# Typed graph attention, linear attention mix and gated feed-forward on selected nodes

A Trainium2 kernel in raw Bass, and a series of changes to it. Each change is traced through the code, then its result is given.

The kernel runs in stages, the later ones as two printed blocks, over 25 tiles of 128 nodes and 33 blocks of 1536 edges, each edge block being three groups of four columns. The edge stage first scans the edges for attention scores: indirect DMAs gather key rows, the scalar engine builds a one-hot `ohT` from `dist`, the tensor engine spreads query rows and the vector engine multiplies and reduces into `scores`. It then weights gathered value rows into messages while a linear-attention mixer runs over the node tiles in the same loop through `bodies`. The last stage combines, normalises, gates and ranks the nodes and applies the feed-forward layer. One arena, `work`, is carved anew for each phase, and semaphores counted per group, per tile, per tile parity or per `Chain` order the reuse of its buffers.

## The inputs

The reference program's inputs, by name, type and shape:

~~~text
x: float32 [3125, 256]
src: int32 [50000]
dst: int32 [50000]
edge_attr_16: float32 [50000, 16]
edge_type_3: int32 [50000]
node_type_6: int32 [3125]
L0_gnn_Wk: float32 [6, 256, 256]
L0_gnn_bk: float32 [6, 256]
L0_gnn_Wq: float32 [6, 256, 256]
L0_gnn_bq: float32 [6, 256]
L0_gnn_Wv: float32 [6, 256, 256]
L0_gnn_bv: float32 [6, 256]
L0_gnn_relation_pri: float32 [3, 8]
L0_gnn_Wa: float32 [3, 32, 32]
L0_gnn_Wm: float32 [3, 32, 32]
L0_gnn_ln_g: float32 [256]
L0_gnn_ln_b: float32 [256]
L0_mix_Wqkv: float32 [768, 256]
L0_mix_ln1_g: float32 [256]
L0_mix_ln1_b: float32 [256]
L0_mix_W1: float32 [256, 256]
L0_mix_b1: float32 [256]
L0_mix_W2: float32 [256, 256]
L0_mix_b2: float32 [256]
L0_mix_ln2_g: float32 [256]
L0_mix_ln2_b: float32 [256]
L0_ffn_attention_mask: float32 [8, 1, 1, 128]
L0_ffn_wr: float32 [256, 1]
L0_ffn_br: float32 [1]
L0_ffn_w1: float32 [256, 1024]
L0_ffn_b1: float32 [1024]
L0_ffn_w2: float32 [1024, 256]
L0_ffn_b2: float32 [256]
~~~

## The kernel

This version passes the check below. Parts that the changes do not touch are left out, as marked.

~~~python
from contextlib import ExitStack
import numpy as np
import concourse.bass as bass
import concourse.mybir as mybir
F32 = mybir.dt.float32
I32 = mybir.dt.int32
BF16 = mybir.dt.bfloat16
ALU = mybir.AluOpType
ACT = mybir.ActivationFunctionType
AX = mybir.AxisListType.X
RMAX = bass.bass_isa.ReduceOp.max
RADD = bass.bass_isa.ReduceOp.add
ds = bass.ds
P = 128
N, D = 3125, 256
C = D // P
H, DK = 8, 32
NTY, ETY = 6, 3
NT = -(-N // P)
NP = NT * P
LAST = N - (NT - 1) * P
NS = (N + NTY * (P - 1)) // P
TW = (2 * ETY + 1) * D
E = 50000
EG = 4
GB = 3
EB = EG * GB
NB = -(-E // (P * EB))
ET = NB * EB
NG = ET // EG
WIN = 64
NPASS = -(-N // WIN)
ERAW = -(-ET // P)
F = 4 * D
FJ = F // P
KSEL = max(1, int(0.5 * N)) - 1
EPS_LN, EPS_ATTN = 1e-5, 1e-6
BIG = -3.0e38
def build(nc, a, out):
    def scratch(name, shape, dt=F32):
        return nc.dram_tensor(name, shape, dt, kind="Internal").ap()
# ... lines 42 to 47 left out
    with ExitStack() as ctx:
        def sb(name, shape, dt=F32):
            return ctx.enter_context(nc.sbuf_tensor(name, shape, dt))
        class Arena:
            def __init__(self, name, size):
                self.t, self.size, self.at = sb(name, [P, size]), size, 0
            def reset(self):
                self.at = 0
            def take(self, *shape):
                n = int(np.prod(shape))
                v = self.t[:, self.at:self.at + n]
                self.at += n
                assert self.at <= self.size, self.at
                if len(shape) == 2:
                    return v.rearrange("p (a b) -> p a b", b=shape[1])
                if len(shape) == 3:
                    return v.rearrange("p (a b c) -> p a b c", b=shape[1], c=shape[2])
                return v
# ... lines 66 to 70 left out
        ident = sb("ident", [P, P])
        ones = sb("ones", [P, P])
        wqkvT = sb("wqkvT", [P, C, 3 * D])
        w1T = sb("w1T", [P, C, D])
# ... lines 75 to 85 left out
        iota_p = sb("iota_p", [P, 1])
        iota_w = sb("iota_w", [P, WIN])
        nhalf = sb("nhalf", [P, NT])
        idx_k = sb("idx_k", [P, ET], I32)
        idx_v = sb("idx_v", [P, ET], I32)
        dstf = sb("dstf", [P, ET])
        typf = sb("typf", [P, ET])
        rel = sb("rel", [P, ET])
        base0 = sb("base0", [P, NG])
        base_f = sb("base_f", [P, NG])
        base_n = sb("base_n", [P, NG])
        base_i = sb("base_i", [P, NG], I32)
        bad = sb("bad", [P, 4])
        good = sb("good", [P, 1])
        eps = sb("eps", [P, 1])
        off = sb("off", [P, 1])
        npass_i = sb("npass_i", [P, 1], I32)
        kvd = sb("kvd", [P, C, 132])
        w_all = sb("w_all", [P, NT])
        sel = sb("sel", [P, NT])
        idxb = sb("idxb", [P, GB, EG], I32)
        wall = big.take(NTY, C, 3 * D)
        big.reset()
        sty = [big.take(ET, H) for _ in range(ETY)]
        big.reset()
        fw1 = big.take(C, F)
        fw2 = big.take(FJ, D)
# ... lines 113 to 117 left out
        valid = work.take(ET)
        iota_wi = work.take(WIN).bitcast(I32)
        iota_pi = work.take(1).bitcast(I32)
        perm_i = work.take(P).bitcast(I32)
# ... lines 122 to 156 left out
        smax, gmax, ssum, gsum = (sb(n, [P, ETY * H]) for n in ("smax", "gmax", "ssum", "gsum"))
        pos_i = sb("pos_i", [P, NT], I32)
        slot_ty = sb("slot_ty", [P, NS])
        slot_tyi = sb("slot_tyi", [P, NS], I32)
        from_i = sb("from_i", [P, NS], I32)
        to_i = sb("to_i", [P, NS], I32)
        idx_from = sb("idx_from", [P, 2], I32)
        idx_to = sb("idx_to", [P, 2], I32)
        bias6 = sb("bias6", [NTY, 3 * D])
        gath = work.take(EB, D)
        qwin = work.take(GB, D)
        dst_b = work.take(GB, EG * P).bitcast(I32)
        dist = work.take(GB, EG * P)
        ohT = work.take(GB, EG * P)
        prod = work.take(2, 2 * D)
        part = work.take(2, 2 * H)
        work.reset()
        gath2 = work.take(EB, D)
        onehot = [work.take(EG, WIN) for _ in range(GB)]
        msgs = [work.take(EG, D) for _ in range(GB)]
        qmin = work.take(D)
        qexp = work.take(D)
        qf = work.take(D)
        tx = work.take(D)
        x1 = work.take(D)
        hT = work.take(D)
        x2m = work.take(D)
        xa = work.take(D)
        xT2 = work.take(2 * D)
        den = work.take(H)
        sts, mvs, sd, rss = work.take(2, 6), work.take(2, 2), work.take(2), work.take(2)
        work.reset()
        ga = work.take(2, D)
        gb = work.take(2, D)
        xo = work.take(2, D)
        x3 = work.take(2, D)
        st3, mv3, rs3 = work.take(2, 6), work.take(2, 2), work.take(2, 2)
        st4, mv4, rs4 = work.take(2, 6), work.take(2, 2), work.take(2, 2)
        gate = work.take(2, 2)
        w_t = work.take(P)
        xo2 = work.take(D)
        fh = work.take(2, F)
        yb = work.take(2, D)
        rank = work.take(2, 2)
# ... lines 201 to 205 left out
        ps = [ctx.enter_context(nc.psum_tensor(f"ps{i}", [P, 512], F32)) for i in range(8)]
        stage_sems, stage_no, settled = [], [0], [None]
        def sem(name):
            stage_sems.append(nc.alloc_semaphore(name=f"s{stage_no[0]}_{name}"))
            return stage_sems[-1]
        def pair(name):
            return [sem(f"{name}0"), sem(f"{name}1")]
        def new_stage():
# ... lines 214 to 216 left out
            stage_sems.clear()
            stage_no[0] += 1
            settled[0] = sem("settled")
        def settle(eng):
            eng.sem_inc(settled[0], 1)
        class Tile:
            def __init__(self, i, k, n):
                self.i, self.k, self.n, self.t = i, k, n, 2 * i + k
            def at(self, d):
                j = self.k + d
                v = Tile(self.i + j // 2, j % 2, self.n)
                return None if isinstance(v.t, int) and not 0 <= v.t < self.n else v
        def over(eng, n, body, lead=0, lag=0):
            for t in range(2):
                body(Tile(0, t, n))
            end = (n - 1) // 2
            with eng.Fori(1, end) as i:
                body(Tile(i, 0, n))
                body(Tile(i, 1, n))
            for t in range(2 * end, n):
                body(Tile(t // 2, t % 2, n))
        def seen(eng, event, tile, unit=1):
            if tile is not None:
                eng.wait_ge(event[tile.k], unit * (tile.i + 1))
        def seen_all(eng, event, n, unit=1):
            seen(eng, event, Tile((n - 1) // 2, (n - 1) % 2, n), unit)
            seen(eng, event, Tile((n - 2) // 2, (n - 2) % 2, n), unit)
        class Chain:
            def __init__(self, eng, s):
                self.eng, self.s, self.base, self.n, self.start, self.per = eng, s, 0, 0, 0, None
            def __call__(self, ins):
                ins.then_inc(self.s, 1)
                self.n += 1
                self.eng.wait_ge(self.s, self.base + self.n)
            def turn(self, t, per):
                self.base, self.n, self.per = self.start + t * per, 0, per
            def close(self, runs):
# ... lines 254 to 256 left out
            def straight(self):
                self.start = self.base + self.n
                self.base, self.n = self.start, 0
        def chunks(v):
            return v.rearrange("p (c n) -> p c n", c=C)
        def grouped(v):
            return v.rearrange("p (g k) -> p g k", k=EG)
# ... lines 264 to 287 left out
        with nc.Block() as block:
# ... lines 289 to 323 left out
                def spread(dst, src, n):
                    sp.dma_start(dst, src.to_broadcast([P, n])).then_inc(s_vec, 16)
# ... lines 326 to 423 left out
                def body(t):
                    load(t.at(1))
                    store(t.at(-2))
# ... lines 427 to 444 left out
                def body(t):
                    front(t.at(1))
                    seen(act, acc_done, t.at(-2))
                    seen(act, k_ps, t)
                    act.activation(vf[t.k][:, :, 0:P], chunks(ps[4 + t.k][:, 0:D]), ACT.Copy).then_inc(v_done[t.k], 1)
                    seen(act, kf_done, t.at(-2))
                    seen(act, min_done, t)
                    act.activation(kexp[:, t.k, :], kmin[:, t.k, :], ACT.Exp).then_inc(exp_done[t.k], 1)
# ... lines 453 to 486 left out
            def _(pe):
# ... lines 488 to 492 left out
                pe.matmul(ps[7][:, 0:NTY * NT], tri, flat, start=True, stop=True)
                pe.matmul(ps[7][:, 256:256 + NTY * NT], ones[:, :], flat, start=True, stop=True).then_inc(s_tysum, 1)
                pe.wait_ge(s_rawf, 1)
                for j in range(3):
# ... lines 497 to 524 left out
                def body(t):
                    front(t.at(1))
                    seen(pe, xT_done, t)
                    seen(pe, kf_done, t.at(-2))
                    seen(pe, v_done, t.at(-2))
                    for j in range(2):
                        for ch in range(C):
                            ins = pe.matmul(ps[2 + 2 * j + t.k][:, 0:D], xT_s[:, t.k, ch * P:(ch + 1) * P],
                                            wqkvT[:, ch, (1 + j) * D:(2 + j) * D], start=(ch == 0), stop=(ch == C - 1))
                    ins.then_inc(k_ps[t.k], 1)
                    back(t.at(-1))
                front(Tile(0, 0, NT))
                over(pe, NT, body)
                back(Tile((NT - 1) // 2, 0, NT), LAST)
                pe.matmul(ps[6][:, 0:2 * 129], zero[:, 0:P], zero[:, 0:2 * 129], start=False, stop=True).then_inc(s_closed, 1)
                pe.wait_ge(s_permf, 1)
                pe.transpose(ps[7][:, 0:NS], perm_f[0:NS, :], ident[0:NS, 0:NS]).then_inc(s_permT, 1)
# ... lines 542 to 590 left out
            def _(dve):
# ... lines 592 to 665 left out
                def front(t):
# ... lines 667 to 669 left out
                    dve.tensor_scalar(row, row, mv_all[:, ds(t.t, 1), 0:1].rearrange("p a b -> p (a b)"),
                                      rstd_all[:, ds(t.t, 1)], ALU.subtract, ALU.mult).then_inc(xn_done[t.k], 1)
                def back(t):
                    if t is None:
# ... lines 674 to 678 left out
                def body(t):
                    front(t.at(1))
                    seen(dve, k_ps, t)
                    seen(dve, exp_done, t.at(-2))
                    dve.tensor_scalar(kmin[:, t.k, :], ps[2 + t.k][:, 0:D], 0.0, None, ALU.min).then_inc(min_done[t.k], 1)
                    back(t.at(-1))
# ... lines 685 to 739 left out
        pool_turn = sem("pool_turn")
        win_in, dstb_in, dist_done, oh_done, oh2, msg_done, agg_ps, agg_add = (
            [sem(f"{n}{g}") for g in range(GB)] for n in ("window", "targets", "distance", "onehotT", "onehot", "message",
                                                          "agg_ps", "agg_added"))
# ... lines 744 to 746 left out
        s_fw = sem("ffn_weights_in")
        m_xa, m_T, m_Tc, m_q, m_h, m_min, m_exp, m_gelu, m_kf, m_t, m_y, m_var, m_sd, m_x1, m_x1k, m_fin, m_tx = (
            sem(n) for n in ("mix_xn", "mix_T", "mix_Tc", "mix_q", "mix_h", "mix_min", "mix_exp", "mix_gelu", "mix_kf",
                             "mix_t", "mix_y", "mix_var", "mix_sd", "mix_x1", "mix_x1_kept", "mix_fin", "mix_tx"))
        def passes(eng, first, again):
            n = eng.value_load(npass_i[0:1, 0:1], min_val=1, max_val=NPASS)
            first()
            with eng.If(n > 1):
                with eng.Fori(1, n) as r:
                    again(r)
            return n
        def once(eng, event, t):
            if not (isinstance(t, int) and t < 0):
                eng.wait_ge(event, t + 1)
        def bodies(eng, body):
            for b in range(3):
                body(b, True)
            with eng.Fori(3, NT) as b:
                body(b, True)
            for b in range(NT, NT + 3):
                body(b, True)
            with eng.Fori(NT + 3, NB) as b:
                body(b, False)
        def tile_of(b, back):
            t = b - back
            return None if isinstance(t, int) and not 0 <= t < NT else t
        with nc.Block() as block:
            @block.sync
            def _(sp):
                def scan_pass(r):
                    sp.wait_ge(e1_base, r + 1)
                    settle(sp)
                    with sp.Fori(0, NB) as b:
                        i = r * NB + b
                        for g in range(GB):
                            at = sp.value_load(base_i[0:1, ds(b * GB + g, 1)], min_val=0, max_val=NP - WIN)
                            sp.wait_ge(oh_done[g], i + 1)
                            settle(sp)
                            sp.dma_start(dst_b[0:WIN, g, :],
                                         dst_d.rearrange("(g k) c -> g (k c)", k=EG)[ds(b * GB + g, 1), :]
                                         .to_broadcast([WIN, EG * P])).then_inc(dstb_in[g], 16)
                            sp.wait_ge(q_done[2 * g + 1], i + 1)
                            settle(sp)
                            sp.dma_start(qwin[0:WIN, g, :], tab_d[ds(at, WIN), 2 * ETY * D:TW]).then_inc(win_in[g], 16)
                passes(sp, lambda: scan_pass(0), scan_pass)
                sp.wait_ge(s_alpha, 1)
# ... lines 793 to 796 left out
            def _(pool):
                def gathers(index, idx_sem, got, dst, free):
                    def scan_pass(r):
                        with pool.Fori(0, NB) as b:
                            i = r * NB + b
                            for g in range(GB):
                                for s in sorted({free(EG * g + k) for k in range(EG)}, key=lambda s: s[0]):
                                    pool.wait_ge(s[1], i + 1)
                                settle(pool)
                                pool.tensor_copy(idxb[:, g, :], index[:, ds(b * EB + g * EG, EG)]).then_inc(idx_sem[g], 1)
                                pool.wait_ge(idx_sem[g], i + 1)
                                pool.sem_inc(pool_turn, 1)
                                for k in range(EG):
                                    pool.indirect_dma_start(dst[:, EG * g + k, :], None, table,
                                                            bass.IndirectOffsetOnAxis(ap=idxb[:, g, k:k + 1], axis=0)
                                                            ).then_inc(got[EG * g + k], 16)
                    return passes(pool, lambda: scan_pass(0), scan_pass)
                table = tab_d[0:N, :].rearrange("n (s d) -> (n s) d", d=D)
# ... lines 815 to 818 left out
                pool.partition_all_reduce(gsum[:, :], ssum[:, :], P, RADD).then_inc(s_gsum, 1)
                gathers(idx_v, e2_idx, e2_got, gath2, lambda k: (k // EG, msg_done[k // EG]))
            @block.scalar
            def _(act):
                for g in range(GB):
                    act.sem_inc(oh_done[g], 1)
                def scan_pass(r):
                    act.wait_ge(e1_base, r + 1)
                    settle(act)
                    with act.Fori(0, NB) as b:
                        i = r * NB + b
                        for g in range(GB):
                            act.wait_ge(oh_done[g], i + 1)
                            act.wait_ge(dstb_in[g], 16 * (i + 1))
                            settle(act)
                            act.activation(dist[0:WIN, g, :], dst_b[0:WIN, g, :], ACT.Abs,
                                           bias=base_n[0:WIN, ds(b * GB + g, 1)]).then_inc(dist_done[g], 1)
                            act.wait_ge(q_done[2 * g + 1], i + 1)
                            act.wait_ge(dist_done[g], i + 1)
                            act.activation(ohT[0:WIN, g, :], dist[0:WIN, g, :], ACT.Relu, bias=ones[0:WIN, 0:1],
                                           scale=-1.0).then_inc(oh_done[g], 1)
                passes(act, lambda: scan_pass(0), scan_pass)
                act.wait_ge(s_neg, 1)
                for t in range(ETY):
                    for h in range(H):
                        j = t * H + h
                        act.activation(sty[t][:, :, h], sty[t][:, :, h], ACT.Exp, bias=smax[:, j:j + 1],
                                       accum_out=ssum[:, j:j + 1]).then_inc(s_exp, 1)
                act.wait_ge(s_alpha, 1)
                def body(b, mix):
                    if not mix:
                        return
                    t0, t1, t2, t3 = (tile_of(b, n) for n in range(4))
                    if t0 is not None:
                        once(act, m_T, b - 1)
                        settle(act)
                        act.activation(xa.rearrange("p (a d) -> p a d", a=1), rows[:, ds(t0, 1), :], ACT.Copy).then_inc(m_xa, 1)
                    if t1 is not None or t3 is not None:
                        lo, hi = (0 if t1 is not None else 1), (2 if t3 is not None else 1)
                        once(act, m_var, b - 1)
                        act.activation(sd[:, lo:hi], mvs[:, lo:hi, 1], ACT.Sqrt, bias=eps[:, :]).then_inc(m_sd, 1)
                    if t0 is not None or t2 is not None:
                        lo, hi = (0 if t0 is not None else D), (2 * D if t2 is not None else D)
                        once(act, m_q, b - 1 if t0 is not None else NT - 1)
                        once(act, m_h, b - 3)
                        once(act, m_T, b)
                        act.activation(xT2[:, lo:hi], ps[5][:, lo:hi], ACT.Copy).then_inc(m_Tc, 1)
                    if t1 is not None:
                        once(act, m_x1, t1)
                        settle(act)
                        act.activation(rows[:, ds(t1, 1), :], x1.rearrange("p (a d) -> p a d", a=1), ACT.Copy
                                       ).then_inc(m_x1k, 1)
                    if t2 is not None:
                        once(act, m_y, t2 - 1)
                        once(act, m_h, t2)
                        for j in range(C):
                            ins = act.activation(hT[:, j * P:(j + 1) * P], ps[6][:, j * P:(j + 1) * P], ACT.Gelu,
                                                 bias=b1c[:, j:j + 1])
                        ins.then_inc(m_gelu, 1)
                    if t0 is not None:
                        once(act, m_kf, t0 - 1)
                        once(act, m_min, t0)
                        act.activation(qexp, qmin, ACT.Exp).then_inc(m_exp, 1)
                bodies(act, body)
            @block.tensor
            def _(pe):
                for s in q_done:
                    pe.sem_inc(s, 1)
                def scan_pass(r):
                    with pe.Fori(0, NB) as b:
                        i = r * NB + b
                        for g in range(GB):
                            pe.wait_ge(oh_done[g], i + 2)
                            pe.wait_ge(win_in[g], 16 * (i + 1))
                            for u in range(2):
                                pe.wait_ge(prod_done[2 * g + u], i + 1)
                                for k in range(2):
                                    e = 2 * u + k
                                    ins = pe.matmul(ps[2 * g + u][:, k * D:(k + 1) * D], ohT[0:WIN, g, e * P:(e + 1) * P],
                                                    qwin[0:WIN, g, :], start=True, stop=True)
                                ins.then_inc(q_done[2 * g + u], 1)
# ... lines 900 to 910 left out
                def body(b, mix):
                    t0, t1, t2, t3 = (tile_of(b, n) if mix else None for n in range(4))
                    sums(b, 0)
                    if t1 is not None:
                        once(pe, m_x1, t1 - 1)
                        once(pe, m_kf, t1)
                        for ch in range(C):
                            ins = pe.matmul(ps[4][:, ch * 132:(ch + 1) * 132], qf[:, ch * P:(ch + 1) * P], kvd[:, ch, :],
                                            start=True, stop=True)
                        ins.then_inc(m_t, 1)
                    if t3 is not None:
                        once(pe, m_fin, t3 - 1)
                        once(pe, m_gelu, t3)
                        for ch in range(C):
                            ins = pe.matmul(ps[7][:, 0:D], hT[:, ch * P:(ch + 1) * P], w2T[:, ch, :],
                                            start=(ch == 0), stop=(ch == C - 1))
                        ins.then_inc(m_y, 1)
                    sums(b, 1)
                    if t0 is not None or t2 is not None:
                        once(pe, m_Tc, b - 1)
                        if t0 is not None:
                            once(pe, m_xa, t0)
                        if t2 is not None:
                            once(pe, m_x1, t2)
                        settle(pe)
                        for src, lo, t in ((xa, 0, t0), (x1, D, t2)):
                            if t is not None:
                                for ch in range(C):
                                    ins = pe.transpose(ps[5][:, lo + ch * P:lo + (ch + 1) * P], src[:, ch * P:(ch + 1) * P],
                                                       ident[:, :])
                        ins.then_inc(m_T, 1)
                    sums(b, 2)
                    if t0 is not None:
                        once(pe, m_kf, t0 - 1)
                        once(pe, m_Tc, b)
                        for o in range(C):
                            for ch in range(C):
                                ins = pe.matmul(ps[3][:, o * P:(o + 1) * P], wqkvT[:, ch, o * P:(o + 1) * P],
                                                xT2[:, ch * P:(ch + 1) * P], start=(ch == 0), stop=(ch == C - 1))
                        ins.then_inc(m_q, 1)
                    if t2 is not None:
                        once(pe, m_gelu, t2 - 1)
                        once(pe, m_Tc, b)
                        for o in range(C):
                            for ch in range(C):
                                ins = pe.matmul(ps[6][:, o * P:(o + 1) * P], w1T[:, ch, o * P:(o + 1) * P],
                                                xT2[:, D + ch * P:D + (ch + 1) * P], start=(ch == 0), stop=(ch == C - 1))
                        ins.then_inc(m_h, 1)
                def again(r):
                    with pe.Fori(0, NB) as b:
                        for g in range(GB):
                            sums(r * NB + b, g)
                passes(pe, lambda: bodies(pe, body), again)
            @block.vector
            def _(dve):
                n = dve.value_load(npass_i[0:1, 0:1], min_val=1, max_val=NPASS)
                for s in prod_done + msg_done + agg_ps + agg_add:
                    dve.sem_inc(s, 1)
                c = Chain(dve, vc)
                c(dve.memset(eps[:, :], EPS_LN))
                c(dve.memset(scores, 0.0))
                c.straight()
                start = c.start
                def windows(base_sem):
                    c(dve.tensor_scalar(base_f[:, :], base0[:, :], good[:, :], off[:, :], ALU.mult, ALU.add))
                    c(relative(base_f))
                    c(dve.tensor_scalar(base_n[:, :], base_f[:, :], iota_p[:, :], -1.0, ALU.add, ALU.mult))
                    c(dve.scalar_tensor_tensor(off[:, :], bad[:, 1:2], float(WIN), off[:, :], ALU.mult, ALU.add))
                    dve.tensor_copy(base_i[:, :], base_f[:, :]).then_inc(base_sem, 1)
                def scan_pass(r):
                    c.base, c.n = start + r * (4 + 2 * GB * NB), 0
                    windows(e1_base)
                    with dve.Fori(0, NB) as b:
                        i = r * NB + b
                        c.base, c.n = start + r * (4 + 2 * GB * NB) + 4 + b * 2 * GB, 0
                        for q in range(2 * GB):
                            for k in range(2):
                                dve.wait_ge(e1_got[2 * q + k], 16 * (i + 1))
                            dve.wait_ge(q_done[q], i + 2)
                            dve.tensor_tensor(prod[:, q % 2, :], gath[:, 2 * q:2 * q + 2, :].rearrange("p k d -> p (k d)"),
                                              ps[q][:, :], ALU.mult).then_inc(prod_done[q], 1)
                            dve.wait_ge(prod_done[q], i + 2)
                            c(dve.tensor_reduce(part[:, q % 2, :], prod[:, q % 2, :].rearrange("p (s d) -> p s d", d=DK),
                                                AX, ALU.add))
                            sc = scores[:, ds(b * EB + 2 * q, 2), :]
                            ins = dve.tensor_tensor(sc, sc, part[:, q % 2, :].rearrange("p (k h) -> p k h", k=2), ALU.add)
                        ins.then_inc(e1_end, 1)
                scan_pass(0)
                with dve.If(n > 1):
                    with dve.Fori(1, n) as r:
                        scan_pass(r)
# ... lines 1002 to 1028 left out
                def messages(i, b, g):
                    dve.wait_ge(agg_ps[g], i + 1)
                    settle(dve)
                    dve.tensor_tensor(onehot[g], iota_w[:, :].rearrange("p (a w) -> p a w", a=1).to_broadcast([P, EG, WIN]),
                                      rel[:, ds(b * EB + g * EG, EG)].rearrange("p (k w) -> p k w", w=1)
                                      .to_broadcast([P, EG, WIN]), ALU.is_equal).then_inc(oh2[g], 1)
                    for k in range(EG):
                        dve.wait_ge(e2_got[EG * g + k], 16 * (i + 1))
                    settle(dve)
                    dve.tensor_tensor(msgs[g].rearrange("p k (h d) -> p k h d", d=DK),
                                      gath2[:, EG * g:EG * (g + 1), :].rearrange("p k (h d) -> p k h d", d=DK),
                                      scores[:, ds(b * EB + EG * g, EG), :].rearrange("p k (h d) -> p k h d", d=1)
                                      .to_broadcast([P, EG, H, DK]), ALU.mult).then_inc(msg_done[g], 1)
                def add(i, g, at):
                    dve.wait_ge(agg_add[(g - 1) % GB], i + 1 + (g > 0))
                    dve.wait_ge(agg_ps[g], i + 2)
                    settle(dve)
                    win = cols[:, :, ds(at, WIN)]
                    dve.tensor_tensor(win, win, ps[g][:, 0:C * WIN].rearrange("p (c w) -> p c w", c=C), ALU.add
                                      ).then_inc(agg_add[g], 1)
                cs, cd = Chain(dve, vb), Chain(dve, vd)
                def body(b, mix):
                    t0, t1, t2, t3 = (tile_of(b, k) if mix else None for k in range(4))
                    m = cs
                    if mix and not isinstance(b, int):
                        m = cd
                        m.turn(b - 3, 8)
                    at = [dve.value_load(base_i[0:1, ds(b * GB + g, 1)], min_val=0, max_val=NP - WIN) for g in range(GB)]
                    messages(b, b, 0)
                    if t1 is not None:
                        once(dve, m_t, t1 - 1)
                        once(dve, m_exp, t1)
                        dve.scalar_tensor_tensor(qf, ps[3][:, 0:D], 0.0, qexp, ALU.max, ALU.add).then_inc(m_kf, 1)
                    messages(b, b, 1)
                    add(b, 0, at[0])
                    if t1 is not None:
                        once(dve, m_t, t1)
                        t3d = ps[4][:, 0:2 * 132].rearrange("p (c m) -> p c m", c=C)
                        m(dve.tensor_scalar(den.rearrange("p (c h) -> p c h", c=C), t3d[:, :, P:P + 4], EPS_ATTN, None, ALU.add))
                        m(dve.reciprocal(den, den))
                        m(dve.tensor_tensor(tx.rearrange("p (c h d) -> p c h d", c=C, d=DK),
                                            t3d[:, :, 0:P].rearrange("p c (h d) -> p c h d", d=DK),
                                            den.rearrange("p (c h d) -> p c h d", c=C, d=1).to_broadcast([P, C, 4, DK]),
                                            ALU.mult))
                        txa = tx.rearrange("p (a d) -> p a d", a=1)
                        dve.tensor_tensor(txa, txa, rows[:, ds(t1, 1), :], ALU.add).then_inc(m_tx, 1)
                    if t3 is not None:
                        once(dve, m_y, t3)
                        m(dve.tensor_tensor(x2m, ps[7][:, 0:D], vecs["L0_mix_b2"][:, :], ALU.add))
                        xm = x2m.rearrange("p (a d) -> p a d", a=1)
                        once(dve, m_x1k, t3)
                        settle(dve)
                        m(dve.tensor_tensor(xm, xm, rows[:, ds(t3, 1), :], ALU.add))
                    if t1 is not None:
                        once(dve, m_tx, t1)
                        dve.bn_stats(sts[:, 0, :], tx) if False else None
                        settle(dve)
                        ins = dve.bn_stats(sts[:, 0, :], tx)
                    if t3 is not None:
                        ins = dve.bn_stats(sts[:, 1, :], x2m)
                    if t1 is not None or t3 is not None:
                        m(ins)
                        settle(dve)
                    if t1 is not None:
                        ins = dve.bn_aggr(mvs[:, 0, :], sts[:, 0, :])
                    if t3 is not None:
                        ins = dve.bn_aggr(mvs[:, 1, :], sts[:, 1, :])
                    if t1 is not None or t3 is not None:
                        ins.then_inc(m_var, 1)
                    messages(b, b, 2)
                    add(b, 1, at[1])
                    if t1 is not None or t3 is not None:
                        lo, hi = (0 if t1 is not None else 1), (2 if t3 is not None else 1)
                        once(dve, m_sd, b - 1)
                        m(dve.reciprocal(rss[:, lo:hi], sd[:, lo:hi]))
                    if t1 is not None:
                        dve.scalar_tensor_tensor(tx, tx, mvs[:, 0, 0:1], vecs["L0_mix_ln1_g"][:, :], ALU.subtract, ALU.mult)
                    if t3 is not None:
                        ins = dve.scalar_tensor_tensor(x2m, x2m, mvs[:, 1, 0:1], vecs["L0_mix_ln2_g"][:, :], ALU.subtract,
                                                       ALU.mult)
                        m(ins)
                    elif t1 is not None:
                        m(dve.tensor_copy(den[:, 0:1], den[:, 0:1]))
                    if t1 is not None:
                        once(dve, m_T, b if t2 is not None or t0 is not None else b - 1)
                        once(dve, m_x1k, t1 - 1)
                        dve.scalar_tensor_tensor(x1, tx, rss[:, 0:1], vecs["L0_mix_ln1_b"][:, :], ALU.mult, ALU.add
# ... lines 1116 to 1156 left out
        with nc.Block() as block:
# ... lines 1158 to 1177 left out
            def _(pool):
# ... lines 1179 to 1184 left out
                def rsqrt(t, mv, rs, var, done):
# ... lines 1186 to 1188 left out
                    settle(pool)
                    pool.tensor_scalar(rs[:, t.k, 1:2], mv[:, t.k, 1:2], EPS_LN, None, ALU.add).then_inc(done[t.k], 1)
                    pool.wait_ge(done[t.k], 2 * t.i + 1)
                    pool.tensor_tensor(rs[:, t.k, 0:1], rs[:, t.k, 1:2], nhalf[:, 0:1], ALU.pow).then_inc(done[t.k], 1)
                def body(t):
                    rsqrt(t.at(-1), mv4, rs4, ln4_var, ln4_rs)
                    rsqrt(t, mv3, rs3, ln3_var, ln3_rs)
# ... lines 1196 to 1198 left out
            def _(act):
                def take(t):
                    if t is None:
                        return
                    seen(act, ga_T, t.at(-2))
                    settle(act)
                    act.activation(chunks(ga[:, t.k, :]), cols[:, :, ds(t.t * P, P)], ACT.Copy).then_inc(ga_in[t.k], 1)
# ... lines 1206 to 1211 left out
                def body(t):
                    take(t.at(1))
                    put(t.at(-2))
                take(Tile(0, 0, NT))
                over(act, NT, body)
                put(Tile((NT - 2) // 2, 1, NT))
                put(Tile((NT - 1) // 2, 0, NT))
                act.wait_ge(s_gT, 1)
                act.activation(w_t[0:NT, :], ps[4][0:NT, 0:P], ACT.Copy).then_inc(s_gTc, 1)
                act.wait_ge(s_gin, 16)
                act.wait_ge(s_nw, 1)
                act.wait_ge(s_gst, 16)
                def ffn(t):
                    seen(act, out_ok, t.at(-2))
                    seen(act, cnt_ok, t.at(-1))
                    settle(act)
                    act.activation(scr_a[:, 0:N], w_b[:, 0:N], ACT.Sign, bias=nw[:, ds(t.t, 1)],
                                   accum_out=rank[:, t.k, 0:1]).then_inc(cnt_ok[t.k], 1)
                    seen(act, y_ps, t.at(-2))
                    seen(act, h_ps, t)
                    for j in range(FJ):
                        ins = act.activation(fh[:, t.k, j * P:(j + 1) * P], ps[2 * t.k + j // 4][:, (j % 4) * P:(j % 4 + 1) * P],
                                             ACT.Gelu_apprx_tanh, bias=fb1[:, j:j + 1])
                    ins.then_inc(h_ok[t.k], 1)
                over(act, NT, ffn)
            @block.tensor
            def _(pe):
                def turn(t, src, event, ready, used, bank):
                    if t is None:
                        return
                    seen(pe, ready, t)
                    seen(pe, used, t.at(-2))
                    settle(pe)
                    for ch in range(C):
                        ins = pe.transpose(ps[bank + t.k][:, ch * P:(ch + 1) * P], src[:, t.k, ch * P:(ch + 1) * P],
                                           ident[:, :])
                    ins.then_inc(event[t.k], 1)
                def body(t):
                    turn(t.at(-2), x3, x3_T, x3_ok, x3_Tc, 2)
                    turn(t, ga, ga_T, ga_in, gb_ok, 0)
                over(pe, NT, body)
                turn(Tile((NT - 2) // 2, 1, NT), x3, x3_T, x3_ok, x3_Tc, 2)
                turn(Tile((NT - 1) // 2, 0, NT), x3, x3_T, x3_ok, x3_Tc, 2)
                seen_all(pe, gate_ok, NT)
                pe.transpose(ps[4][0:NT, 0:P], w_all[:, :], ident[:, :]).then_inc(s_gT, 1)
# ... lines 1257 to 1269 left out
                def ffn(t):
                    up(t.at(1))
                    seen(pe, h_ok, t)
                    seen(pe, out_ok, t.at(-2))
                    for j in range(FJ):
                        ins = pe.matmul(ps[6 + t.k][:, 0:D], fh[:, t.k, j * P:(j + 1) * P], fw2[:, j, :],
                                        start=(j == 0), stop=(j == FJ - 1))
                    ins.then_inc(y_ps[t.k], 1)
                up(Tile(0, 0, NT))
                over(pe, NT, ffn)
            @block.vector
            def _(dve):
                c = Chain(dve, vc)
                def finish(t):
                    if t is None:
                        return
                    seen(dve, x3_T, t.at(-2))
                    dve.wait_ge(ln4_rs[t.k], 2 * t.i + 2)
                    c(dve.tensor_scalar(x3[:, t.k, :], gb[:, t.k, :], mv4[:, t.k, 0:1], rs4[:, t.k, 0:1], ALU.subtract,
                                        ALU.mult).then_inc(x3_ok[t.k], 1)) if False else \
                        dve.tensor_scalar(x3[:, t.k, :], gb[:, t.k, :], mv4[:, t.k, 0:1], rs4[:, t.k, 0:1], ALU.subtract,
                                          ALU.mult).then_inc(x3_ok[t.k], 1)
                    seen(dve, x3_ok, t)
                    settle(dve)
                    dve.tensor_tensor(rows[:, ds(t.t, 1), :], gb[:, ds(t.k, 1), :], x3[:, ds(t.k, 1), :], ALU.add)
                    c(dve.tensor_tensor_reduce(xo2, x3[:, t.k, :], wr[:, :], 1.0, 0.0, ALU.mult, ALU.add,
                                               gate[:, t.k, 0:1]))
                    settle(dve)
                    dve.tensor_tensor(w_all[:, ds(t.t, 1)], gate[:, t.k, 0:1], br[:, :], ALU.add).then_inc(gate_ok[t.k], 1)
                def combine(t):
                    if t is None:
                        return
                    dve.wait_ge(ln3_rs[t.k], 2 * t.i + 2)
                    g = gb[:, t.k, :]
                    c(dve.scalar_tensor_tensor(g, ps[t.k][:, 0:D], mv3[:, t.k, 0:1], vecs["L0_gnn_ln_g"][:, :],
                                               ALU.subtract, ALU.mult))
                    c(dve.scalar_tensor_tensor(g, g, rs3[:, t.k, 0:1], vecs["L0_gnn_ln_b"][:, :], ALU.mult, ALU.add))
                    seen(dve, x_in, t, 16)
                    c(dve.tensor_tensor(g, g, xo[:, t.k, :], ALU.add))
                    settle(dve)
                    ga3 = gb[:, ds(t.k, 1), :]
                    dve.tensor_tensor(ga3, ga3, rows[:, ds(t.t, 1), :], ALU.add).then_inc(gb_ok[t.k], 1)
                    seen(dve, gb_ok, t)
                    settle(dve)
                    c(dve.bn_stats(st4[:, t.k, :], g))
                    settle(dve)
                    dve.bn_aggr(mv4[:, t.k, :], st4[:, t.k, :]).then_inc(ln4_var[t.k], 1)
                cd3, cs3 = Chain(dve, vc), Chain(dve, vf3)
                def body(t):
                    nonlocal c
                    dynamic = not isinstance(t.t, int)
                    c = cd3 if dynamic else cs3
                    if dynamic:
                        c.turn(t.t - 2, 6)
                    finish(t.at(-2))
                    combine(t.at(-1))
                    seen(dve, ga_T, t)
                    settle(dve)
                    c(dve.bn_stats(st3[:, t.k, :], ps[t.k][:, 0:D]))
                    settle(dve)
                    dve.bn_aggr(mv3[:, t.k, :], st3[:, t.k, :]).then_inc(ln3_var[t.k], 1)
                    assert not dynamic or c.n == 6, c.n
# ... lines 1332 to 1362 left out
_INS = ["x", "src", "dst", "edge_type_3", "node_type_6", "L0_gnn_Wk", "L0_gnn_bk", "L0_gnn_Wq", "L0_gnn_bq",
# ... lines 1364 to 1366 left out
def kernel(**inputs):
# ... lines 1368 to 1377 left out
    for name, v in lay.items():
        arrays[f"in_{name}"] = v
        args[name] = nc.dram_tensor(f"in_{name}", v.shape, mybir.dt.from_np(v.dtype), kind="ExternalInput").ap()
    out = nc.dram_tensor("out_0", (N, D), F32, kind="ExternalOutput").ap()
# ... lines 1382 to 1385 left out
~~~

## The check

Each version is built for the chip and then run in the instruction-level simulator with its race detector on. The run must end, and the outputs must be finite and agree with the reference within bounds. A version can fail by a data race (a PSUM bank conflict among them), a semaphore race, a deadlock, NaN or inf, wrong values, a read of memory that it has not written, or a refusal by the build. The simulator fills memory that was never written with NaN and refuses most reads of bytes that still belong to an earlier tile.

## Change 1, to the kernel above

~~~diff
--- before.py
+++ after.py
@@ -97,7 +97,6 @@
         base_i = sb("base_i", [P, NG], I32)
         bad = sb("bad", [P, 4])
         good = sb("good", [P, 1])
-        eps = sb("eps", [P, 1])
         off = sb("off", [P, 1])
         npass_i = sb("npass_i", [P, 1], I32)
         kvd = sb("kvd", [P, C, 132])
@@ -185,6 +184,7 @@
         xT2 = work.take(2 * D)
         den = work.take(H)
         sts, mvs, sd, rss = work.take(2, 6), work.take(2, 2), work.take(2), work.take(2)
+        eps = work.take(1)
         work.reset()
         ga = work.take(2, D)
         gb = work.take(2, D)
@@ -856,7 +856,7 @@
                     if t1 is not None or t3 is not None:
                         lo, hi = (0 if t1 is not None else 1), (2 if t3 is not None else 1)
                         once(act, m_var, b - 1)
-                        act.activation(sd[:, lo:hi], mvs[:, lo:hi, 1], ACT.Sqrt, bias=eps[:, :]).then_inc(m_sd, 1)
+                        act.activation(sd[:, lo:hi], mvs[:, lo:hi, 1], ACT.Sqrt, bias=eps).then_inc(m_sd, 1)
                     if t0 is not None or t2 is not None:
                         lo, hi = (0 if t0 is not None else D), (2 * D if t2 is not None else D)
                         once(act, m_q, b - 1 if t0 is not None else NT - 1)
@@ -967,7 +967,7 @@
                 for s in prod_done + msg_done + agg_ps + agg_add:
                     dve.sem_inc(s, 1)
                 c = Chain(dve, vc)
-                c(dve.memset(eps[:, :], EPS_LN))
+                c(dve.memset(eps, EPS_LN))
                 c(dve.memset(scores, 0.0))
                 c.straight()
                 start = c.start
@@ -1223,7 +1223,6 @@
                 act.wait_ge(s_gst, 16)
                 def ffn(t):
                     seen(act, out_ok, t.at(-2))
-                    seen(act, cnt_ok, t.at(-1))
                     settle(act)
                     act.activation(scr_a[:, 0:N], w_b[:, 0:N], ACT.Sign, bias=nw[:, ds(t.t, 1)],
                                    accum_out=rank[:, t.k, 0:1]).then_inc(cnt_ok[t.k], 1)
~~~

The change takes `eps` from the `work` arena instead of a tensor of its own, and drops the `cnt_ok` wait on the previous tile in the scalar engine's `ffn`. Two things are to be checked: whether successive `ACT.Sign` writes of `scr_a` stay ordered, and whether the column of `eps` holds `EPS_LN` from its `memset` to its last read.

`scr_a[:, 0:N]` has no slot index, so the `ACT.Sign` of every tile writes the same bytes; `rank[:, t.k, 0:1]` alternates. For tiles 0 and 1, `t.at(-2)` is `None`, so the `out_ok` and `y_ps` lines wait for nothing, and `settle(act)` only increments. The one wait left between the two activations is `h_ps` for tile 0, which gates the `Gelu_apprx_tanh`. The first `Sign` reports its end through `cnt_ok[0]`, and the deleted line read that. Queue order does not replace it: issue in order on one queue does not show that the first write has ended. The two writes of `scr_a` race.

`eps` now sits at column 9500 of `work`, after `rss`. The scan's `part` covers columns 9472 to 9503, so `tensor_reduce` at odd `q` overwrites `EPS_LN` after the `memset`. That is a second fault, but it only alters values, which are compared after the run. The race detector stops the run at tile 1's `Sign`.

Verdict: it fails with a data race.

Result: the version failed with a data race.

~~~text
RaceCondition: Single-core race (core 0)
WRITE(work) without proper synchronization with prior op WRITE(work) which is Activation instruction #728, but this WRITE is only synchronized with Activation instructions through #727.
Prior Instruction I-4816 : ACT Activation out=[dt.bfloat16@work_set+10130:[[20480, 128], [1, 3125]], dt.float32@work_set+5036:[[10240, 128], [1, 1]]] in=[dt.float32@mid_set:[[3200, 128], [1, 3125]], dt.float32@work_set+5040:[[10240, 128], [1, 1]], 1, 0] func=ActivationFunctionType.Sign  update:S[s3_larger_counted0]++1
[cut]
~~~

## Change 2, to the kernel above

~~~diff
--- before.py
+++ after.py
@@ -226,7 +226,7 @@
                 j = self.k + d
                 v = Tile(self.i + j // 2, j % 2, self.n)
                 return None if isinstance(v.t, int) and not 0 <= v.t < self.n else v
-        def over(eng, n, body, lead=0, lag=0):
+        def over(eng, n, body):
             for t in range(2):
                 body(Tile(0, t, n))
             end = (n - 1) // 2
@@ -759,9 +759,9 @@
             if not (isinstance(t, int) and t < 0):
                 eng.wait_ge(event, t + 1)
         def bodies(eng, body):
-            for b in range(3):
+            for b in range(4):
                 body(b, True)
-            with eng.Fori(3, NT) as b:
+            with eng.Fori(4, NT) as b:
                 body(b, True)
             for b in range(NT, NT + 3):
                 body(b, True)
@@ -828,14 +828,13 @@
                     with act.Fori(0, NB) as b:
                         i = r * NB + b
                         for g in range(GB):
-                            act.wait_ge(oh_done[g], i + 1)
                             act.wait_ge(dstb_in[g], 16 * (i + 1))
                             settle(act)
-                            act.activation(dist[0:WIN, g, :], dst_b[0:WIN, g, :], ACT.Abs,
+                            act.activation(dist[0:WIN, g % 2, :], dst_b[0:WIN, g, :], ACT.Abs,
                                            bias=base_n[0:WIN, ds(b * GB + g, 1)]).then_inc(dist_done[g], 1)
                             act.wait_ge(q_done[2 * g + 1], i + 1)
                             act.wait_ge(dist_done[g], i + 1)
-                            act.activation(ohT[0:WIN, g, :], dist[0:WIN, g, :], ACT.Relu, bias=ones[0:WIN, 0:1],
+                            act.activation(ohT[0:WIN, g, :], dist[0:WIN, g % 2, :], ACT.Relu, bias=ones[0:WIN, 0:1],
                                            scale=-1.0).then_inc(oh_done[g], 1)
                 passes(act, lambda: scan_pass(0), scan_pass)
                 act.wait_ge(s_neg, 1)
@@ -1052,7 +1051,7 @@
                     m = cs
                     if mix and not isinstance(b, int):
                         m = cd
-                        m.turn(b - 3, 8)
+                        m.turn(b - 4, 8)
                     at = [dve.value_load(base_i[0:1, ds(b * GB + g, 1)], min_val=0, max_val=NP - WIN) for g in range(GB)]
                     messages(b, b, 0)
                     if t1 is not None:
@@ -1081,7 +1080,6 @@
                         m(dve.tensor_tensor(xm, xm, rows[:, ds(t3, 1), :], ALU.add))
                     if t1 is not None:
                         once(dve, m_tx, t1)
-                        dve.bn_stats(sts[:, 0, :], tx) if False else None
                         settle(dve)
                         ins = dve.bn_stats(sts[:, 0, :], tx)
                     if t3 is not None:
@@ -1285,10 +1283,8 @@
                         return
                     seen(dve, x3_T, t.at(-2))
                     dve.wait_ge(ln4_rs[t.k], 2 * t.i + 2)
-                    c(dve.tensor_scalar(x3[:, t.k, :], gb[:, t.k, :], mv4[:, t.k, 0:1], rs4[:, t.k, 0:1], ALU.subtract,
-                                        ALU.mult).then_inc(x3_ok[t.k], 1)) if False else \
-                        dve.tensor_scalar(x3[:, t.k, :], gb[:, t.k, :], mv4[:, t.k, 0:1], rs4[:, t.k, 0:1], ALU.subtract,
-                                          ALU.mult).then_inc(x3_ok[t.k], 1)
+                    dve.tensor_scalar(x3[:, t.k, :], gb[:, t.k, :], mv4[:, t.k, 0:1], rs4[:, t.k, 0:1], ALU.subtract,
+                                      ALU.mult).then_inc(x3_ok[t.k], 1)
                     seen(dve, x3_ok, t)
                     settle(dve)
                     dve.tensor_tensor(rows[:, ds(t.t, 1), :], gb[:, ds(t.k, 1), :], x3[:, ds(t.k, 1), :], ALU.add)
~~~

The change peels four iterations in `bodies`, indexes `dist` by `g % 2`, drops the scalar engine's `oh_done` wait, and removes unused parameters and dead expressions. Two things are to be checked: whether each `ACT.Abs` write of a `dist` slot is ordered after the `ACT.Relu` that last read it, and whether `cs` and `cd` wait for the right counts with `m.turn(b - 4, 8)`.

Groups 0 and 2 now share slot 0 of `dist`; group 1 has slot 1. Inside a block, group 2's `Abs` comes after `act.wait_ge(dist_done[1], i + 1)`. That wait sees the end of an activation queued behind group 0's `Relu`, and the Trainium skill ("PSUM — Partial Sum Buffer") calls the scalar queue strict FIFO.

Between blocks, group 2's `Relu` of block 0 reads slot 0 and raises `oh_done[2]` to 2. The next activation is group 0's `Abs` of block 1, which writes slot 0. Its one wait is `dstb_in[0]` at 32. The sync engine starts that DMA once `oh_done[0]` is 2, which is group 0's `Relu`; its last wait on `oh_done[2]` asked for 1, the initial increment. Nothing ahead of this `Abs` waits for group 2's `Relu`, so the write races with its read.

The chains hold. `cd` starts at `b` = 4 with base 0, and its eight `m` calls wait for 1 to 8 on `vd`; `cs` keeps a running total on `vb`. The run breaks at the `Abs` on `dist`.

Verdict: it fails with a data race.

Result: the version failed with a data race.

~~~text
RaceCondition: Single-core race (core 0)
WRITE(work) without proper synchronization with prior op READ(work) which is Activation instruction #281, but this WRITE is only synchronized with Activation instructions through #280.
Prior Instruction I-2197 : ACT Activation wait:S[s2_distance2]>=R[Activation_tmp_2158] out=[dt.float32@work_set+7936:[[10240, 64], [1, 512]]] in=[dt.float32@work_set+5376:[[10240, 64], [1, 512]], dt.float32@ones_set:[[128, 64], [1, 1]], -1, 0] func=ActivationFunctionType.Relu  update:S[s2_onehotT2]++1
Current Instruction I-2170 : ACT Activation out=[dt.float32@work_set+5376:[[10240, 64], [1, 512]]] in=[dt.int32@work_set+3840:[[10240, 64], [1, 512]], dt.float32@base_n_set:R[Activation_tmp_2168][[99, 64], [1, 1]], 1, 0] func=ActivationFunctionType.Abs  update:S[s2_distance0]++1
~~~

## Change 3, to the kernel above

~~~diff
--- before.py
+++ after.py
@@ -166,7 +166,7 @@
         gath = work.take(EB, D)
         qwin = work.take(GB, D)
         dst_b = work.take(GB, EG * P).bitcast(I32)
-        dist = work.take(GB, EG * P)
+        dist = work.take(2, EG * P)
         ohT = work.take(GB, EG * P)
         prod = work.take(2, 2 * D)
         part = work.take(2, 2 * H)
@@ -185,6 +185,7 @@
         xT2 = work.take(2 * D)
         den = work.take(H)
         sts, mvs, sd, rss = work.take(2, 6), work.take(2, 2), work.take(2), work.take(2)
+        eps = work.take(1)
         work.reset()
         ga = work.take(2, D)
         gb = work.take(2, D)
@@ -828,14 +829,13 @@
                     with act.Fori(0, NB) as b:
                         i = r * NB + b
                         for g in range(GB):
-                            act.wait_ge(oh_done[g], i + 1)
                             act.wait_ge(dstb_in[g], 16 * (i + 1))
                             settle(act)
-                            act.activation(dist[0:WIN, g, :], dst_b[0:WIN, g, :], ACT.Abs,
+                            act.activation(dist[0:WIN, g % 2, :], dst_b[0:WIN, g, :], ACT.Abs,
                                            bias=base_n[0:WIN, ds(b * GB + g, 1)]).then_inc(dist_done[g], 1)
                             act.wait_ge(q_done[2 * g + 1], i + 1)
                             act.wait_ge(dist_done[g], i + 1)
-                            act.activation(ohT[0:WIN, g, :], dist[0:WIN, g, :], ACT.Relu, bias=ones[0:WIN, 0:1],
+                            act.activation(ohT[0:WIN, g, :], dist[0:WIN, g % 2, :], ACT.Relu, bias=ones[0:WIN, 0:1],
                                            scale=-1.0).then_inc(oh_done[g], 1)
                 passes(act, lambda: scan_pass(0), scan_pass)
                 act.wait_ge(s_neg, 1)
@@ -856,7 +856,7 @@
                     if t1 is not None or t3 is not None:
                         lo, hi = (0 if t1 is not None else 1), (2 if t3 is not None else 1)
                         once(act, m_var, b - 1)
-                        act.activation(sd[:, lo:hi], mvs[:, lo:hi, 1], ACT.Sqrt, bias=eps[:, :]).then_inc(m_sd, 1)
+                        act.activation(sd[:, lo:hi], mvs[:, lo:hi, 1], ACT.Sqrt, bias=eps).then_inc(m_sd, 1)
                     if t0 is not None or t2 is not None:
                         lo, hi = (0 if t0 is not None else D), (2 * D if t2 is not None else D)
                         once(act, m_q, b - 1 if t0 is not None else NT - 1)
@@ -967,7 +967,7 @@
                 for s in prod_done + msg_done + agg_ps + agg_add:
                     dve.sem_inc(s, 1)
                 c = Chain(dve, vc)
-                c(dve.memset(eps[:, :], EPS_LN))
+                c(dve.memset(eps, EPS_LN))
                 c(dve.memset(scores, 0.0))
                 c.straight()
                 start = c.start
@@ -1081,7 +1081,6 @@
                         m(dve.tensor_tensor(xm, xm, rows[:, ds(t3, 1), :], ALU.add))
                     if t1 is not None:
                         once(dve, m_tx, t1)
-                        dve.bn_stats(sts[:, 0, :], tx) if False else None
                         settle(dve)
                         ins = dve.bn_stats(sts[:, 0, :], tx)
                     if t3 is not None:
@@ -1285,10 +1284,8 @@
                         return
                     seen(dve, x3_T, t.at(-2))
                     dve.wait_ge(ln4_rs[t.k], 2 * t.i + 2)
-                    c(dve.tensor_scalar(x3[:, t.k, :], gb[:, t.k, :], mv4[:, t.k, 0:1], rs4[:, t.k, 0:1], ALU.subtract,
-                                        ALU.mult).then_inc(x3_ok[t.k], 1)) if False else \
-                        dve.tensor_scalar(x3[:, t.k, :], gb[:, t.k, :], mv4[:, t.k, 0:1], rs4[:, t.k, 0:1], ALU.subtract,
-                                          ALU.mult).then_inc(x3_ok[t.k], 1)
+                    dve.tensor_scalar(x3[:, t.k, :], gb[:, t.k, :], mv4[:, t.k, 0:1], rs4[:, t.k, 0:1], ALU.subtract,
+                                      ALU.mult).then_inc(x3_ok[t.k], 1)
                     seen(dve, x3_ok, t)
                     settle(dve)
                     dve.tensor_tensor(rows[:, ds(t.t, 1), :], gb[:, ds(t.k, 1), :], x3[:, ds(t.k, 1), :], ALU.add)
~~~

The change gives `dist` two slots indexed by `g % 2`, drops the scalar engine's `oh_done` wait, takes `eps` from `work`, and removes dead expressions. Two things are to be checked: whether the column of `eps` is disjoint from every buffer written between its `memset` and its last read, and whether each rewrite of a `dist` slot is ordered after the `ACT.Relu` reading it.

With `dist` at 1024 columns, the first carving is 3072 + 768 + 1536 + 1024 + 1536 + 1024 + 32 = 8992 columns from `gath`, and `part` is 8960 to 8991. The second carving still comes to 9500 through `rss`, so `eps` is column 9500, past `part` and past its own neighbours. The `memset` and the `ACT.Sqrt` reads lie in one block, ahead of the stage that uses the third carving. `EPS_LN` stays in place.

Slot 0 of `dist` serves groups 0 and 2. Group 2's `Abs` is covered inside a block by the wait on `dist_done[1]`, an activation behind group 0's `Relu` in a queue that the Trainium skill ("PSUM — Partial Sum Buffer") calls strict FIFO. At the turn of the block, group 2's `Relu` reads slot 0 and group 0's `Abs` follows directly. That `Abs` waits for `dstb_in[0]` alone, and the sync engine's DMA behind it waited for `oh_done[0]`, which group 0's `Relu` raises. The matching rise of `oh_done[2]` is awaited by neither. The rewrite of slot 0 races with the `Relu` reading it.

Verdict: it fails with a data race.

Result: the version failed with a data race.

~~~text
RaceCondition: Single-core race (core 0)
WRITE(work) without proper synchronization with prior op READ(work) which is Activation instruction #281, but this WRITE is only synchronized with Activation instructions through #280.
Prior Instruction I-2197 : ACT Activation wait:S[s2_distance2]>=R[Activation_tmp_2158] out=[dt.float32@work_set+7424:[[10240, 64], [1, 512]]] in=[dt.float32@work_set+5376:[[10240, 64], [1, 512]], dt.float32@ones_set:[[128, 64], [1, 1]], -1, 0] func=ActivationFunctionType.Relu  update:S[s2_onehotT2]++1
Current Instruction I-2170 : ACT Activation out=[dt.float32@work_set+5376:[[10240, 64], [1, 512]]] in=[dt.int32@work_set+3840:[[10240, 64], [1, 512]], dt.float32@base_n_set:R[Activation_tmp_2168][[99, 64], [1, 1]], 1, 0] func=ActivationFunctionType.Abs  update:S[s2_distance0]++1
~~~

## Change 4, to the kernel above

~~~diff
--- before.py
+++ after.py
@@ -759,9 +759,9 @@
             if not (isinstance(t, int) and t < 0):
                 eng.wait_ge(event, t + 1)
         def bodies(eng, body):
-            for b in range(3):
+            for b in range(4):
                 body(b, True)
-            with eng.Fori(3, NT) as b:
+            with eng.Fori(4, NT) as b:
                 body(b, True)
             for b in range(NT, NT + 3):
                 body(b, True)
@@ -1052,7 +1052,7 @@
                     m = cs
                     if mix and not isinstance(b, int):
                         m = cd
-                        m.turn(b - 3, 8)
+                        m.turn(b - 4, 8)
                     at = [dve.value_load(base_i[0:1, ds(b * GB + g, 1)], min_val=0, max_val=NP - WIN) for g in range(GB)]
                     messages(b, b, 0)
                     if t1 is not None:
@@ -1081,7 +1081,6 @@
                         m(dve.tensor_tensor(xm, xm, rows[:, ds(t3, 1), :], ALU.add))
                     if t1 is not None:
                         once(dve, m_tx, t1)
-                        dve.bn_stats(sts[:, 0, :], tx) if False else None
                         settle(dve)
                         ins = dve.bn_stats(sts[:, 0, :], tx)
                     if t3 is not None:
@@ -1285,10 +1284,8 @@
                         return
                     seen(dve, x3_T, t.at(-2))
                     dve.wait_ge(ln4_rs[t.k], 2 * t.i + 2)
-                    c(dve.tensor_scalar(x3[:, t.k, :], gb[:, t.k, :], mv4[:, t.k, 0:1], rs4[:, t.k, 0:1], ALU.subtract,
-                                        ALU.mult).then_inc(x3_ok[t.k], 1)) if False else \
-                        dve.tensor_scalar(x3[:, t.k, :], gb[:, t.k, :], mv4[:, t.k, 0:1], rs4[:, t.k, 0:1], ALU.subtract,
-                                          ALU.mult).then_inc(x3_ok[t.k], 1)
+                    dve.tensor_scalar(x3[:, t.k, :], gb[:, t.k, :], mv4[:, t.k, 0:1], rs4[:, t.k, 0:1], ALU.subtract,
+                                      ALU.mult).then_inc(x3_ok[t.k], 1)
                     seen(dve, x3_ok, t)
                     settle(dve)
                     dve.tensor_tensor(rows[:, ds(t.t, 1), :], gb[:, ds(t.k, 1), :], x3[:, ds(t.k, 1), :], ALU.add)
~~~

The change peels four iterations instead of three in `bodies`, shifts `m.turn` to `b - 4`, and removes two conditional expressions on `False`. Two things are to be checked: whether the counts that `cs` and `cd` wait for match the increments issued before and inside the loop, and whether `finish` still raises `x3_ok` exactly once for each tile.

`bodies` now issues `b` = 0 to 3 as straight code, 4 to 24 in the loop, 25 to 27 straight, and 28 to 32 with `mix` false. On `cs` the printed `m` calls number 0, 6, 6 and 8 for the first four. Each raises `vb` once and waits for the running total, so the count before the loop is 20 and the later straight bodies go on from there. On `cd` a turn has eight calls: three for `den` and `tx`, two for `x2m`, the `bn_stats`, the `rss` reciprocal and the last `x2m` step. `m.turn(b - 4, 8)` gives base 0 at `b` = 4 and 160 at `b` = 24, matching 21 turns of eight increments on `vd`. `once` waits on absolute counts, which are the same for an integer 3 as for a loop value 3.

In `finish` the branch under `if False` was never evaluated. The remaining `tensor_scalar` raises `x3_ok[t.k]` once, and `seen(dve, x3_ok, t)` asks for `t.i + 1`, the number of tiles of that parity so far. `c` still counts 6: one in `finish`, four in `combine`, one in `body`. The dropped `bn_stats` issued nothing.

Verdict: it passes the check.

Result: the version passed the check.

## Change 5, on top of change 4

This one passes the check and is taken as given; later changes start from it.

~~~diff
--- before.py
+++ after.py
@@ -226,7 +226,7 @@
                 j = self.k + d
                 v = Tile(self.i + j // 2, j % 2, self.n)
                 return None if isinstance(v.t, int) and not 0 <= v.t < self.n else v
-        def over(eng, n, body, lead=0, lag=0):
+        def over(eng, n, body):
             for t in range(2):
                 body(Tile(0, t, n))
             end = (n - 1) // 2
@@ -1284,8 +1284,10 @@
                         return
                     seen(dve, x3_T, t.at(-2))
                     dve.wait_ge(ln4_rs[t.k], 2 * t.i + 2)
-                    dve.tensor_scalar(x3[:, t.k, :], gb[:, t.k, :], mv4[:, t.k, 0:1], rs4[:, t.k, 0:1], ALU.subtract,
-                                      ALU.mult).then_inc(x3_ok[t.k], 1)
+                    c(dve.tensor_scalar(x3[:, t.k, :], gb[:, t.k, :], mv4[:, t.k, 0:1], rs4[:, t.k, 0:1], ALU.subtract,
+                                        ALU.mult).then_inc(x3_ok[t.k], 1)) if False else \
+                        dve.tensor_scalar(x3[:, t.k, :], gb[:, t.k, :], mv4[:, t.k, 0:1], rs4[:, t.k, 0:1], ALU.subtract,
+                                          ALU.mult).then_inc(x3_ok[t.k], 1)
                     seen(dve, x3_ok, t)
                     settle(dve)
                     dve.tensor_tensor(rows[:, ds(t.t, 1), :], gb[:, ds(t.k, 1), :], x3[:, ds(t.k, 1), :], ALU.add)
~~~

## Change 6, on top of change 5

~~~diff
--- before.py
+++ after.py
@@ -1222,7 +1222,6 @@
                 act.wait_ge(s_gst, 16)
                 def ffn(t):
                     seen(act, out_ok, t.at(-2))
-                    seen(act, cnt_ok, t.at(-1))
                     settle(act)
                     act.activation(scr_a[:, 0:N], w_b[:, 0:N], ACT.Sign, bias=nw[:, ds(t.t, 1)],
                                    accum_out=rank[:, t.k, 0:1]).then_inc(cnt_ok[t.k], 1)
~~~

The change removes the wait on `cnt_ok` for the previous tile before the `ACT.Sign` activation in the scalar engine's `ffn`. Two things are to be checked: whether the writes of `scr_a` by successive tiles remain ordered without that wait, and whether each slot of `rank` has been read before `accum_out` writes it again.

Each `ACT.Sign` writes `scr_a[:, 0:N]`, a single buffer without a `t.k` index, and signals its end through `cnt_ok[t.k]`. Tiles 0 and 1 are the two straight bodies that `over` issues first. After tile 0's `Sign` the scalar queue holds the `y_ps` line, which is void because `t.at(-2)` is `None`, the wait on `h_ps[0]` for the tensor engine's matmuls, and eight `Gelu_apprx_tanh` activations, the last of which raises `h_ok[0]`. Then tile 1 begins: its `out_ok` line is void too, and `settle(act)` is an increment.

So tile 1's `Sign` is issued with no wait on `cnt_ok[0]` or on `h_ok[0]`, the signals of the activations before it. Issue in order on one queue does not show that the first write has ended. The two writes of `scr_a` are unordered.

`rank` has two slots. Tile `t` returns to slot `t.k` behind `seen(act, out_ok, t.at(-2))`, which stays as in the version it starts from, and tiles 0 and 1 use different slots. The count itself comes from `accum_out`; the race lies in `scr_a`.

Verdict: it fails with a data race.

Result: the version failed with a data race.

~~~text
RaceCondition: Single-core race (core 0)
WRITE(work) without proper synchronization with prior op WRITE(work) which is Activation instruction #728, but this WRITE is only synchronized with Activation instructions through #727.
Prior Instruction I-5014 : ACT Activation out=[dt.bfloat16@work_set+10130:[[20480, 128], [1, 3125]], dt.float32@work_set+5036:[[10240, 128], [1, 1]]] in=[dt.float32@mid_set:[[3200, 128], [1, 3125]], dt.float32@work_set+5040:[[10240, 128], [1, 1]], 1, 0] func=ActivationFunctionType.Sign  update:S[s3_larger_counted0]++1
[cut]
~~~
